# A change to a kernel

A Trainium2 kernel in raw Bass. Each change is traced through the code before it is run; then its result is given, and at the end why.

## The inputs

From the reference program:

~~~python
kernel_name = 'mk_hybrid_d1_jaxref_r8_591ad9'
~~~

The reference program's inputs, by name, type and shape:

~~~text
L0_attn_a_hidden_states: float32 [8, 512, 128]
L0_attn_a_ln_weight: float32 [128]
L0_attn_a_ln_bias: float32 [128]
L0_attn_a_k_weight: float32 [512, 128]
L0_attn_a_q_weight: float32 [512, 128]
L0_attn_a_bias: float32 [128]
L0_attn_b_w_qkv: float32 [384, 128]
L0_attn_b_w_out: float32 [128, 128]
L0_ffn_gate_w: float32 [128, 8]
L0_ffn_gate_b: float32 [8]
L0_ffn_w1: float32 [8, 128, 512]
L0_ffn_b1: float32 [8, 512]
L0_ffn_w2: float32 [8, 512, 128]
L0_ffn_b2: float32 [8, 128]
L0_ffn_ws1: float32 [128, 512]
L0_ffn_bs1: float32 [512]
L0_ffn_ws2: float32 [512, 128]
L0_ffn_bs2: float32 [128]
~~~

## The kernel

This version passes the check below. Parts that the changes do not touch are left out, as marked.

~~~python
from contextlib import ExitStack
import numpy as np
import concourse.bass as bass
from concourse import mybir
ALU = mybir.AluOpType
ACT = mybir.ActivationFunctionType
F32 = mybir.dt.float32
F16 = mybir.dt.float16
BF16 = mybir.dt.bfloat16
U32 = mybir.dt.uint32
I32 = mybir.dt.int32
AX = mybir.AxisListType
RMAX = bass.bass_isa.ReduceOp.max
P = 128
LN_EPS = 1e-5
HEADS, HEAD_DIM = 16, 8
E = 8
TPG = 4
GT = TPG * P
HB = 4
# ... lines 21 to 27 stand in the diff
    engine.wait_ge(semaphore, value)
def settle(engine, passed):
    engine.sem_inc(passed, 1)
def steps(engine, count, unroll, parts):
    most = max(lag for lag, _ in parts)
    first = unroll * (1 + -(-max(0, most - 1) // unroll)) if unroll > 2 else max(2, -(-most // 2) * 2)
    loops = max(0, (count - first) // unroll)
    def straight(s):
        for lag, part in parts:
            u = s - lag
            if 0 <= u < count:
                part(u, u // unroll, u % unroll)
    if loops < 2:
        for s in range(count + most):
            straight(s)
        return
    for s in range(first):
        straight(s)
    with engine.Fori(0, loops) as i:
        for k in range(unroll):
            for lag, part in parts:
                c = (k - lag) % unroll
                h = i + (first + k - lag - c) // unroll
                part(h * unroll + c, h, c)
    for s in range(first + loops * unroll, count + most):
        straight(s)
def build(nc, x_in, ln_w, ln_b, k_w, q_w, a_bias, w_qkv, w_out, gate_w, gate_b,
          w1, b1, w2, b2, ws1, bs1, ws2, bs2, out):
    B, S, D = x_in.shape
    NG = B * S // GT
# ... lines 58 to 72 stand in the diff
            return ctx.enter_context(nc.sbuf_tensor(name, shape, dt))
        def sem(name):
            return ctx.enter_context(nc.semaphore(name))
        X = sb("X", [P, NT, D])
        big = sb("big", [P, NA * 1024])
        w1_stage = big[:, 0:WE]
        w2_stage = big[:, WE:2 * WE]
        carved = [0]
        def carve(shape):
            n = int(np.prod(shape))
            ap = big[:, carved[0]:carved[0] + n]
            carved[0] += n
            names = "abcd"[:len(shape)]
            sizes = dict(zip(names, shape))
            return ap.rearrange(f"p ({' '.join(names)}) -> p {' '.join(names)}", **sizes)
        QT = sb("QT", [P, TOK])
        XTH = QT[:, 0:TOK // 2].bitcast(F16)
        XTL = QT[:, TOK // 2:TOK].bitcast(F16)
        W1H, W1L = sb("W1H", [P, WE], F16), sb("W1L", [P, WE], F16)
        W2H, W2L = sb("W2H", [P, WE], F16), sb("W2L", [P, WE], F16)
        KW, KT, QW = sb("KW", [P, HB, D]), sb("KT", [P, HB * P]), sb("QW", [P, HB, D])
        WQKV, WQKVT = sb("WQKV", [P, 3, D]), sb("WQKVT", [P, 3 * D])
        WO, WOT = sb("WO", [P, D]), sb("WOT", [P, D])
        GWT, GB = sb("GWT", [P, E]), sb("GB", [P, E])
        B1R, B1T = sb("B1R", [(E + 1) * HB, P]), sb("B1T", [P, (E + 1) * HB])
        B2A = sb("B2A", [E + 1, D])
        LNW, LNB = sb("LNW", [P, 1]), sb("LNB", [P, 1])
        ABIAS = sb("ABIAS", [P, D])
        ident, onesf = sb("ident", [P, P]), sb("onesf", [P, P])
        identh = sb("identh", [P, P], F16)
        onesb, before = sb("onesb", [P, P], BF16), sb("before", [P, P], BF16)
        mask = sb("mask", [P, D + HEADS])
        iota_e, region_of = sb("iota_e", [P, TPG, E]), sb("region_of", [P, TPG, E])
        unit_no = sb("unit_no", [P, UNITS])
# ... lines 107 to 111 left out
        S1, S2, SH = scl[:, 0:1], scl[:, 1:2], scl[:, 2:3]
        INV1, INV2 = scl[:, 3:4], scl[:, 4:5]
# ... lines 114 to 118 left out
        PB = sb("PB", [P, 2, HB, GT])
        quarters = PB[:].rearrange("p r b t -> p (r b t)")
        XN = quarters[:, 0:2 * GT].rearrange("p (r t d) -> p r t d", r=2, t=TPG)
        XTF = quarters[:, 2 * GT:4 * GT].rearrange("p (r t) -> p r t", r=2)
        YSQ = quarters[:, 4 * GT:6 * GT].rearrange("p (r t) -> p r t", r=2)
        RN = quarters[:, 6 * GT:8 * GT].rearrange("p (r t) -> p r t", r=2)
        SC, RR = sb("SC", [P, 4, 1024]), sb("RR", [P, 4, 1024])
        SS, RX = sb("SS", [P, 2, TPG]), sb("RX", [P, 2, TPG])
# ... lines 127 to 134 stand in the diff
        IXF = sb("IXF", [P, 2, TPG, 2])
        DD, TH = sb("DD", [P, 2, TPG]), sb("TH", [P, 2, TPG])
        GW = sb("GW", [P, NT, 2])
        OH = sb("OH", [P, 2, 2, TPG, E])
        PM = sb("PM", [P, 2, TPG, E], BF16)
        RUN = sb("RUN", [P, 2, TPG, E], BF16)
        CB, CB2 = sb("CB", [P, 2, TPG, E + 1]), carve([2, 2, TPG, E])
        CT = sb("CT", [E + 1, 2, TPG, P])
        PS2, SLT = carve([2, TPG, E]), carve([2, 2, TPG, E])
        SLF = sb("SLF", [P, 2, TPG, 2])
        SLQ = sb("SLQ", [P, 2, TPG, 2], U32)
        CN, CNI, NTI = sb("CN", [P, E]), sb("CNI", [P, E], I32), sb("NTI", [P, E], I32)
# ... lines 147 to 159 stand in the diff
        KVM = carve([2, D + HEADS])
# ... lines 161 to 167 stand in the diff
        a_read = [sem(f"a_read{i}") for i in range(2)]
        b_read = [sem(f"b_read{i}") for i in range(2)]
        c_read = [sem(f"c_read{i}") for i in range(2)]
        per = NG // 2
        half_units = UNITS // 2
        USES = [("setup", (0, 0), (1, 1), (1, 0)),
                ("query", (0, 0), (per, per), (per, per)),
                ("score", (NA // 2, NA // 2), (0, 0), (0, 0)),
                ("value", (0, 0), (0, 0), (per, per))]
        for layer in range(2):
# ... lines 178 to 192 left out
        names = """x_loaded kw_loaded small_loaded w1_loaded w2_loaded consts_made
# ... lines 194 to 200 left out
            x_bias scattered0 scattered1 h1_ready gelu_done hh_ready hl_ready y_ready x_shared
            cnt_ready table_step table_ready pads_made pads_stored
            xg_loaded0 xg_loaded1 xg_loaded2 xg_loaded3 tr_ready xt2_ready rh_ready rgelu_done rhh_ready
            rhl_ready ro_ready yt_ready dst_ready result_stored0 result_stored1 result_stored2 result_stored3 yg_loaded0 yg_loaded1 x_moe1 x_moe
# ... lines 205 to 211 stand in the diff
        result_stored = [s[f"result_stored{i}"] for i in range(4)]
# ... lines 213 to 218 stand in the diff
            sp.dma_start(X[:, 0:NT // 2, :], x_view[:, 0:NT // 2, :]).then_inc(s["x_loaded"], 16)
            sp.dma_start(X[:, NT // 2:NT, :], x_view[:, NT // 2:NT, :]).then_inc(s["x_loaded"], 16)
            sp.dma_start(KW[:], k_w.rearrange("(b p) d -> p b d", p=P)).then_inc(s["kw_loaded"], 16)
            small = [(LNW[:], ln_w.unsqueeze(1)), (LNB[:], ln_b.unsqueeze(1)),
# ... lines 223 to 225 left out
                     (B1R[0:E * HB, :], b1.rearrange("e (h p) -> (e h) p", p=P)),
                     (B1R[E * HB:(E + 1) * HB, :], bs1.rearrange("(h p) -> h p", p=P)),
                     (B2A[0:E, :], b2), (B2A[E:E + 1, :], bs2.rearrange("(a d) -> a d", a=1))]
            for dst, src in small:
                sp.dma_start(dst, src).then_inc(s["small_loaded"], 16)
            assert len(small) == 12
            sp.dma_start(w1_stage[:, 0:E * HB * P].rearrange("p (e n) -> p e n", e=E),
                         w1.rearrange("e d n -> d e n")).then_inc(s["w1_loaded"], 16)
            sp.dma_start(w1_stage[:, E * HB * P:WE], ws1).then_inc(s["w1_loaded"], 16)
            sp.dma_start(w2_stage[:, 0:E * HB * P].rearrange("p (e h d) -> p e h d", e=E, h=HB),
                         w2.rearrange("e (h p) d -> p e h d", p=P)).then_inc(s["w2_loaded"], 16)
            sp.dma_start(w2_stage[:, E * HB * P:WE].rearrange("p (h d) -> p h d", h=HB),
                         ws2.rearrange("(h p) d -> p h d", p=P)).then_inc(s["w2_loaded"], 16)
            for layer in range(2):
# ... lines 240 to 251 stand in the diff
                def load_rows(u, h, k):
# ... lines 253 to 263 stand in the diff
                                 results_view[:, bass.ds(g * TPG, TPG), :]).then_inc(yg_loaded[k], 16)
                steps(sp, NG, 2, [(0, load_results)])
            def store(g, h, k):
                sp.wait_ge(s["x_moe"], NG + 1 + g)
                sp.dma_start(out_view[:, bass.ds(g * TPG, TPG), :],
                             X[:, bass.ds(g * TPG, TPG), :]).then_inc(s["stored"], 16)
            steps(sp, NG, 2, [(0, store)])
            sp.wait_ge(s["stored"], 16 * NG)
        @block.gpsimd
        def _(pool):
            made = [0]
            def const(ins):
                made[0] += 1
                ins.then_inc(s["consts_made"], 1)
# ... lines 278 to 282 left out
            const(pool.affine_select(out=ident[:], in_=ident[:], compare_op=ALU.not_equal, fill=1.0,
                                     base=0, pattern=[[-1, P]], channel_multiplier=1))
# ... lines 285 to 287 left out
            const(pool.affine_select(out=before[:], in_=onesb[:], compare_op=ALU.is_gt, fill=0.0,
                                     base=0, pattern=[[1, P]], channel_multiplier=-1))
            heads = mask[:, 0:D].rearrange("p (h e) -> p h e", h=HEADS)
            const(pool.memset(mask[:], 1.0))
            for view, inner in ((heads, [[0, HEAD_DIM]]), (mask[:, D:D + HEADS], [])):
                const(pool.affine_select(out=view, in_=view, compare_op=ALU.is_ge, fill=0.0, base=0,
                                         pattern=[[-HEAD_DIM, HEADS]] + inner, channel_multiplier=1))
                const(pool.affine_select(out=view, in_=view, compare_op=ALU.is_ge, fill=0.0,
                                         base=HEAD_DIM - 1, pattern=[[HEAD_DIM, HEADS]] + inner,
# ... lines 297 to 308 left out
            def chain(ins):
                powers[0] += 1
                ins.then_inc(s["idle"], 1)
                pool.wait_ge(s["idle"], powers[0])
            pool.wait_ge(s["k_squares"], HB)
            chain(pool.tensor_scalar(kss[:], kss[:], 1e-24, None, ALU.max))
            power(krs[:], kss[:], HB).then_inc(s["k_rs"], 1)
            def rs_a(g, h, k):
# ... lines 317 to 320 left out
                def step(ins, n):
                    ins.then_inc(s["rs_a"], 1)
                    if n < 6:
                        pool.wait_ge(s["rs_a"], m + n)
# ... lines 325 to 339 left out
            def add_bias(g, h, k):
                pool.wait_ge(s["xn_a"], TPG * (g + 1))
                pool.tensor_tensor(out=X[:, bass.ds(g * TPG, TPG), :], in0=X[:, bass.ds(g * TPG, TPG), :],
                                   in1=ABIAS[:].unsqueeze(1).to_broadcast([P, TPG, D]),
                                   op=ALU.add).then_inc(s["bias_added"], 1)
            pool.wait_ge(s["small_loaded"], 16 * 12)
            steps(pool, NG, 2, [(0, add_bias)])
            def x_scale(g, h, k):
# ... lines 348 to 350 left out
                pool.tensor_scalar(RX[:, k, :], SS[:, k, :], float((1e-12 * (np.pi / 2) ** 9) ** 2), None,
                                   ALU.max).then_inc(s["rx_ready"], 1)
                pool.wait_ge(s["rx_ready"], g * 2 + 1)
                power(RX[:, k, :], RX[:, k, :], TPG).then_inc(s["rx_ready"], 1)
            steps(pool, NG, 2, [(0, x_scale)])
# ... lines 356 to 362 stand in the diff
                    pool.wait_ge(s["x_moe"], 1)
                    pool.memset(VF[:, :, :, D:D + 1], 1.0).then_inc(s["ones_made"], 1)
                    def rs_lin(g, h, k):
                        pool.wait_ge(s["l_mv"], TPG * (g + 1))
                        wait(pool, s["l_xn"], TPG * (g - 1))
                        settle(pool, s["pool_passed"])
                        pool.tensor_scalar(RS[:, k, :], MV[:, k, :, 1], LN_EPS, None,
                                           ALU.add).then_inc(s["l_rs"], 1)
# ... lines 371 to 373 left out
                def rs_gate(g, h, k):
# ... lines 375 to 378 left out
                    pool.tensor_scalar(RS[:, k, :], MV[:, k, :, 1], LN_EPS, None,
                                       ALU.add).then_inc(s["rs_done"], 1)
                    pool.wait_ge(s["rs_done"], n * 2 + 1)
                    power(RS[:, k, :], RS[:, k, :], TPG).then_inc(s["rs_done"], 1)
                def scatter(g, h, k):
# ... lines 384 to 387 left out
                    for t in range(TPG):
                        for c in range(2):
                            pool.indirect_dma_start(
                                routed, bass.IndirectOffsetOnAxis(ap=SLQ[:, k, t, c:c + 1], axis=0),
                                XHL[:, k, t, c, :], None).then_inc(scattered[k], 16)
                steps(pool, NG, 2, [(3, scatter), (0, rs_gate)])
                def store_results(u, h, k):
                    n = layer * UNITS + u
# ... lines 396 to 404 stand in the diff
            act.wait_ge(s["kw_loaded"], 16)
            for b in range(HB):
                act.activation(junk[:, b, :], KW[:, b, :], ACT.Square,
                               accum_out=kss[:, b:b + 1]).then_inc(s["k_squares"], 1)
            def query_affine(g, h, k):
# ... lines 410 to 412 left out
                act.activation(YSQ[:, k, :], PBk[k][:], ACT.Square, scale=LNW[:],
                               bias=LNB[:]).then_inc(s["ysq_a"], 1)
                act.activation(QT[:, bass.ds(g * GT, GT)], PBk[k][:], ACT.Identity, scale=LNW[:],
                               bias=LNB[:]).then_inc(b_read[k], 1)
            def query_norm(g, h, k):
                act.wait_ge(s["norm_a"], g + 1)
                wait(act, s["qt_a"], g - 1)
                act.activation(RN[:, k, :], PC[k][:], ACT.Abs_reciprocal_sqrt,
                               bias=tiny[:]).then_inc(c_read[k], 1)
            act.wait_ge(s["consts_made"], CONSTS)
            steps(act, NG, 2, [(1, query_norm), (0, query_affine)])
            act.wait_ge(s["scales_made"], SCALE_STEPS)
            act.wait_ge(s["w1_loaded"], 32)
            act.activation(W1H[:], w1_stage, ACT.Copy, scale=S1).then_inc(s["w_hi"], 1)
            act.wait_ge(s["w2_loaded"], 32)
            act.activation(W2H[:], w2_stage, ACT.Copy, scale=S2).then_inc(s["w_hi"], 1)
            def root(n, h, k):
# ... lines 430 to 435 left out
                act.activation(RR[:, k, :], u, ACT.Abs_reciprocal_sqrt, scale=-1.0,
                               bias=1.0).then_inc(s["r_ready"], 1)
            def half_angle(n, h, k):
                act.wait_ge(s["c_ready"], n + 1)
                act.activation(RR[:, k, :], RR[:, k, :], ACT.Square, scale=-1.0,
                               bias=1.0).then_inc(s["w_ready"], 1)
# ... lines 442 to 445 left out
            def angle(n, h, k):
# ... lines 447 to 452 left out
                act.activation(SC[:, k, :], RR[:, k, :], ACT.Square,
                               bias=quarter[:]).then_inc(s["sq_ready"], 1)
# ... lines 455 to 470 left out
            for layer in range(2):
                if layer:
# ... lines 473 to 481 left out
                    def lin_turn_out(g, h, k):
                        act.wait_ge(s["l_ot"], g + 1)
                        wait(act, s["l_fin"], g - 1)
                        act.activation(OT[:, k, :], PBk[k][:], ACT.Copy).then_inc(b_read[k], 1)
                    def lin_turn_x(g, h, k):
                        act.wait_ge(s["l_xt"], g + 1)
                        wait(act, s["l_kv_ready"], g - 1)
                        act.activation(XTF[:, k, :], PBk[k][:], ACT.Copy).then_inc(b_read[k], 1)
                    steps(act, NG, 2, [(2, lin_exp), (3, lin_turn_out), (1, lin_turn_x)])
                def turn(g, h, k):
# ... lines 492 to 494 left out
                    act.activation(XTF[:, k, :], PBk[k][:], ACT.Copy).then_inc(s["xtf_ready"], 1)
                    wait(act, s["h1_ready"], layer * NA)
                    if layer == 0:
                        act.wait_ge(s["s_ready"], NA)
                        settle(act, s["act_passed"])
                    act.activation(XTH[:, bass.ds(g * GT, GT)], PBk[k][:], ACT.Copy,
                                   scale=X_SCALE).then_inc(s["xth_ready"], 1)
                def soften(g, h, k):
# ... lines 503 to 505 left out
                    act.activation(TH[:, k, :], DD[:, k, :], ACT.Tanh, scale=0.5).then_inc(s["th_ready"], 1)
# ... lines 507 to 513 left out
                def shared_gelu(n, h, k):
                    m = layer * NA + n
                    act.wait_ge(s["h1_ready"], m + 1)
                    wait(act, s["hl_ready"], m - 3)
                    for b in range(2):
                        col = E * HB + 2 * (k % 2) + b
                        ins = act.activation(HF[:, k, b * GT:(b + 1) * GT], PA[k % 2][:, b * GT:(b + 1) * GT],
                                             ACT.Gelu, scale=INV1, bias=B1T[:, col:col + 1])
                    ins.then_inc(a_read[k % 2], 1)
                wait(act, s["hl_ready"], layer * NA)
                wait(act, s["rhl_ready"], layer * UNITS)
# ... lines 525 to 537 stand in the diff
                steps(act, UNITS, 4, [(0, routed_gelu)])
        @block.tensor
        def _(pe):
            pe.wait_ge(s["consts_made"], CONSTS)
            pe.wait_ge(s["k_normed"], HB)
            for b in range(HB):
                last = pe.transpose(PBk[0][:, b * P:(b + 1) * P], KW[:, b, :], ident[:])
            last.then_inc(s["setup_t"], 1)
# ... lines 546 to 548 left out
            pe.transpose(PBk[1][:, 3 * P:4 * P], WO[:], ident[:]).then_inc(s["setup_t"], 1)
            nb = (E + 1) * HB
            pe.transpose(PC[0][:, 0:nb], B1R[:], ident[0:nb, 0:nb]).then_inc(s["setup_t"], 1)
            def query_turn(g, h, k):
                pe.wait_ge(s["xn_a"], TPG * (g + 1))
                wait(pe, b_read[k], used("B", "query", k) + h)
                for t in range(TPG):
                    last = pe.transpose(PBk[k][:, t * P:(t + 1) * P], XN[:, k, t, :], ident[:])
                last.then_inc(s["yt_a"], 1)
            def query_sum(g, h, k):
                pe.wait_ge(s["ysq_a"], g + 1)
                wait(pe, c_read[k], used("C", "query", k) + h)
                pe.matmul(PC[k][:], onesf[:], YSQ[:, k, :]).then_inc(s["norm_a"], 1)
            steps(pe, NG, 2, [(1, query_sum), (0, query_turn)])
            def score(n, h, k):
# ... lines 564 to 566 left out
                for b in range(2):
                    blk = 2 * (k % 2) + b
                    last = pe.matmul(PA[k % 2][:, b * GT:(b + 1) * GT], KT[:, blk * P:(blk + 1) * P],
                                     QT[:, bass.ds(g * GT, GT)])
                last.then_inc(s["s_ready"], 1)
            pe.wait_ge(b_read[0], 1)
            steps(pe, NA, 4, [(0, score)])
            def value(n, h, k):
# ... lines 575 to 579 left out
                for t in range(TPG):
                    for b in range(HB):
                        last = pe.matmul(PC[slot][:, t * D:(t + 1) * D], PB[:, slot, b, t * P:(t + 1) * P],
                                         QW[:, b, :], start=(b == 0), stop=(b == HB - 1))
                last.then_inc(s["o_ready"], 1)
            steps(pe, NA, 4, [(0, value)])
            for layer in range(2):
                if layer:
                    part = "linear"
                    def lin_qkv(g, h, k):
# ... lines 590 to 593 left out
                        for t in range(TPG):
                            last = pe.matmul(PA[k][:, t * 2 * D:(t + 1) * 2 * D],
                                             XTF[:, k, t * P:(t + 1) * P], WQKVT[:, D:3 * D])
                        last.then_inc(s["l_kv_ready"], 1)
                    def lin_state(g, h, k):
                        pe.wait_ge(a_read[k], read("A", part, k, 2 * h))
                        wait(pe, b_read[k], used("B", part, k) + 3 * h + 1)
                        for t in range(TPG):
                            last = pe.matmul(PBk[k][:, 0:D + 1], KF[:, k, t, :], VF[:, k, t, :],
# ... lines 603 to 634 left out
                def turn(g, h, k):
# ... lines 636 to 638 left out
                    for t in range(TPG):
                        last = pe.transpose(PBk[k][:, t * P:(t + 1) * P], XN[:, k, t, :], ident[:])
                    last.then_inc(s["xt_ready"], 1)
                def gate(g, h, k):
# ... lines 643 to 645 left out
                    for t in range(TPG):
                        last = pe.matmul(PC[k][:, t * E:(t + 1) * E], XTF[:, k, t * P:(t + 1) * P], GWT[:])
                    last.then_inc(s["gate_ready"], 1)
                def place(g, h, k):
# ... lines 650 to 658 left out
                    for t in range(TPG):
                        last = pe.transpose(PC[k][0:E + 1, t * P:(t + 1) * P], CB[:, k, t, :], ident[:])
                    last.then_inc(s["cbt_ready"], 1)
                    pe.wait_ge(c_read[k], read("C", gp, k, 4 * h + 2))
                    for t in range(TPG):
                        last = pe.matmul(PC[k][:, t * D:(t + 1) * D], CT[:, k, t, :], B2A[:])
                    last.then_inc(s["bias_ready"], 1)
                steps(pe, NG, 2, [(3, place), (2, gate), (1, turn)])
                wait(pe, b_read[0], used("B", f"count{layer}", 0))
                pe.wait_ge(s["run_ready"], (layer + 1) * NG)
                pe.matmul(PBk[0][:, 0:E], onesb[:], RUN[:, 0, 0, :]).then_inc(s["cnt_ready"], 1)
                sp_ = f"shared{layer}"
                def shared_up(n, h, k):
                    g, m = 2 * h + k // 2, layer * NA + n
                    pe.wait_ge(b_read[k // 2], read("B", gp, k // 2, h))
                    wait(pe, a_read[k % 2], used("A", sp_, k % 2) + 2 * h + k // 2)
                    for b in range(2):
                        c = (E * HB + 2 * (k % 2) + b) * P
                        o = PA[k % 2][:, b * GT:(b + 1) * GT]
                        xh, xl = XTH[:, bass.ds(g * GT, GT)], XTL[:, bass.ds(g * GT, GT)]
                        pe.matmul(o, W1H[:, c:c + P], xh, start=True, stop=False)
                        pe.matmul(o, W1H[:, c:c + P], xl, start=False, stop=False)
                        last = pe.matmul(o, W1L[:, c:c + P], xh, start=False, stop=True)
                    last.then_inc(s["h1_ready"], 1)
                def shared_down(n, h, k):
# ... lines 684 to 688 left out
                    for t in range(TPG):
                        o = PC[slot][:, t * D:(t + 1) * D]
                        for b in range(HB):
                            c = (E * HB + b) * P
                            hh, hl = HH[:, slot, b, t * P:(t + 1) * P], HL[:, slot, b, t * P:(t + 1) * P]
                            pe.matmul(o, hh, W2H[:, c:c + P], start=(b == 0), stop=False)
                            pe.matmul(o, hh, W2L[:, c:c + P], start=False, stop=False)
                            last = pe.matmul(o, hl, W2H[:, c:c + P], start=False, stop=(b == HB - 1))
                    last.then_inc(s["y_ready"], 1)
                pe.wait_ge(s["w_split"], 2)
                steps(pe, NA, 4, [(0, shared_up), (2, shared_down)])
                rp = f"routed{layer}"
# ... lines 701 to 739 stand in the diff
            def stats_a(g, h, k):
                wait(dve, s["mv_a"], TPG * (g - 1))
                for t in range(TPG):
                    dve.bn_stats(BN[:, k, t, :], X[:, bass.ds(g * TPG + t, 1), :].rearrange(
# ... lines 744 to 767 left out
            dve.tensor_copy(KT[:], PBk[0][:]).then_inc(b_read[0], 1)
            dve.wait_ge(s["setup_t"], 2)
            dve.tensor_copy(WOT[:], PBk[1][:, 3 * P:4 * P]).then_inc(s["dve_setup"], 1)
            dve.tensor_copy(WQKVT[:], PBk[1][:, 0:3 * P]).then_inc(b_read[1], 1)
            dve.wait_ge(s["setup_t"], 3)
            dve.tensor_copy(B1T[:], PC[0][:, 0:(E + 1) * HB]).then_inc(c_read[0], 1)
            dve.wait_ge(s["x_loaded"], 32)
            dve.wait_ge(s["consts_made"], CONSTS)
# ... lines 776 to 787 left out
            def scale(ins):
# ... lines 789 to 844 left out
            for layer in range(2):
# ... lines 846 to 1015 left out
                def places(g, h, k):
                    n = layer * NG + g
                    dve.wait_ge(s["pos_ready"], n + 1)
                    dve.tensor_tensor(PS2[:, k, :, :], PC[k][:, 0:TPG * E].rearrange("p (t e) -> p t e", t=TPG),
                                      region_of[:], ALU.add).then_inc(c_read[k], 1)
# ... lines 1021 to 1025 left out
                    for c in range(2):
                        dve.tensor_reduce(SLF[:, k, :, c], SLT[:, k, c, :, :], AX.X,
                                          ALU.add).then_inc(s["slf_ready"], 1)
# ... lines 1029 to 1031 left out
                def add_bias(g, h, k):
                    n = layer * NG + g
                    dve.wait_ge(s["bias_ready"], n + 1)
                    dve.tensor_tensor(X[:, xg(g), :], PC[k][:].rearrange("p (t d) -> p t d", t=TPG),
                                      X[:, xg(g), :], ALU.add).then_inc(c_read[k], 1)
# ... lines 1037 to 1041 left out
                def shared_split(n, h, k):
# ... lines 1043 to 1048 left out
                    dve.tensor_scalar(HH[:, slot, b, :], hf, SH, None, ALU.mult).then_inc(s["hh_ready"], 1)
# ... lines 1050 to 1052 left out
                def shared_add(n, h, k):
# ... lines 1054 to 1058 left out
                    dve.scalar_tensor_tensor(X[:, xg(g), :], PC[slot][:].rearrange("p (t d) -> p t d", t=TPG),
                                             INV2, X[:, xg(g), :], ALU.mult, ALU.add).then_inc(c_read[slot], 1)
                def table():
                    n = [layer * TABLE_STEPS]
                    def step(ins):
                        n[0] += 1
                        ins.then_inc(s["table_step"], 1)
                        dve.wait_ge(s["table_step"], n[0])
                    one = slice(0, 1)
# ... lines 1068 to 1093 stand in the diff
                table()
                steps(dve, NA, 4, [(3, shared_add), (0, shared_split)])
                def routed_copy(u, h, k):
                    m = layer * UNITS + u
# ... lines 1098 to 1125 stand in the diff
                    dve.wait_ge(c_read[k], read("C", sp_, k, h))
                    for t in range(TPG):
                        row = X[:, bass.ds(g * TPG + t, 1), :].rearrange("p a d -> p (a d)")
                        for c in range(2):
                            gate = GW[:, bass.ds(g * TPG + t, 1), c]
                            y = YG[:, k, (2 * t + c) * D:(2 * t + c + 1) * D]
                            ins = dve.scalar_tensor_tensor(row, y, gate, row, ALU.mult, ALU.add)
                            if c == 0:
                                ins.then_inc(s["x_moe1"], 1)
                                dve.wait_ge(s["x_moe1"], TPG * n + t + 1)
                    ins.then_inc(s["x_moe"], 1)
# ... lines 1137 to 1156 left out
~~~

## The check

Each version is built for the chip and then run in the instruction-level simulator with its race detector on. The run must end, and the outputs must be finite and agree with the reference within bounds. A version can fail by a data race, a semaphore race, a deadlock, NaN or inf, wrong values, a read of memory that it has not written, or a refusal by the build. The simulator fills memory that was never written with NaN and refuses most reads of bytes that still belong to an earlier tile. The race detector takes semaphore waits and drains, with what follows from them, as order. Queue order serves between TensorE's matmuls and transposes, except in the row-tile case below; on another engine it does not order a compute instruction's write after an earlier compute instruction's read, whatever the distance. It also counts as data races, when nothing orders them, two engines on one PSUM bank and 32-partition quadrant, reads included; two matmuls from different row tiles of one tiling mode into one bank and quadrant; and two Pool instructions in which different Q7 cores both read or both write the same 16 partitions, the cores being counted from each operand's start partition. A wait on an engine's compute instruction covers its earlier compute instructions. Most reads of SBUF or PSUM bytes last written under another tensor's name are refused, padding included.

## Change 1, to the kernel above

~~~diff
--- before.py
+++ after.py
@@ -21,7 +21,8 @@
 X_SCALE = 1024.0
 ROW = 2 * P + 2
 QUARTER_PI = float(np.pi / 4)
-RING_SLOTS = 2
+RS_TILES = 2
+RU = RS_TILES * P
 def wait(engine, semaphore, value):
     if isinstance(value, int) and value <= 0:
         return
@@ -58,15 +59,15 @@
     NT = NG * TPG
     TOK = NT * P
     assert D == P and S == GT
-    REGION = TOK + P
-    UNITS = (2 * TOK + E * (P - 1)) // P + 1
+    REGION = TOK + RU
+    UNITS = (2 * TOK + E * (RU - 1)) // RU
     UNITS = -(-UNITS // 4) * 4
-    SPARE = UNITS - 2 * TOK // P
+    SPARE = UNITS - 2 * TOK // RU
     PADS = E + SPARE
     NA = 2 * NG
     WE = (E + 1) * HB * P
-    routed = nc.dram_tensor("routed_rows", [E * REGION + SPARE * P, ROW], F16).ap()
-    results = nc.dram_tensor("expert_results", [2 * TOK + PADS * P, D], F32).ap()
+    routed = nc.dram_tensor("routed_rows", [E * REGION + SPARE * RU, ROW], F16).ap()
+    results = nc.dram_tensor("expert_results", [2 * TOK + PADS * RU, D], F32).ap()
     ctx = ExitStack()
     with ctx:
         def sb(name, shape, dt=F32):
@@ -127,8 +128,10 @@
         junk = sb("junk", [P, TPG, D])
         XHL = carve([2 * TPG * ROW]).bitcast(F16).rearrange("p (r t c n) -> p r t c n", r=2, t=TPG, c=2)
         HF = SC
+        parts_at = carved[0]
         HH = carve([2 * HB * GT // 2]).bitcast(F16).rearrange("p (r b t) -> p r b t", r=2, b=HB)
         HL = carve([2 * HB * GT // 2]).bitcast(F16).rearrange("p (r b t) -> p r b t", r=2, b=HB)
+        HHF, HLF = HH.rearrange("p r b t -> p r (b t)"), HL.rearrange("p r b t -> p r (b t)")
         LG = sb("LG", [P, 2, TPG, E])
         MX = sb("MX", [P, 2, TPG, 8])
         IX = sb("IX", [P, 2, TPG, 8], U32)
@@ -147,13 +150,17 @@
         PADF, PADI = sb("PADF", [P, E]), sb("PADI", [P, E], I32)
         NTF, CUM, JUMP = sb("NTF", [P, E]), sb("CUM", [P, E]), sb("JUMP", [P, E])
         UE, UR, UM = sb("UE", [P, UNITS]), sb("UR", [P, UNITS]), sb("UM", [P, UNITS])
-        UEI, URI = sb("UEI", [P, UNITS], I32), sb("URI", [P, UNITS], I32)
-        pad_rows = carve([PADS * ROW // 2]).bitcast(F16).rearrange("p (e n) -> p e n", e=PADS)
-        XG = carve([2 * ROW]).bitcast(F16).rearrange("p (r n) -> p r n", r=4)
-        XT2 = sb("XT2", [P, 2, 2, P], F16)
-        YT = carve([4, D])
-        DST = sb("DST", [P, 4, 1], U32)
+        URI = sb("URI", [P, UNITS], I32)
+        UW, UB = sb("UW", [P, UNITS], I32), sb("UB", [P, UNITS], I32)
+        pad_rows = carve([PADS * RS_TILES * ROW // 2]).bitcast(F16).rearrange("p (e r n) -> p e r n",
+                                                                              e=PADS, r=RS_TILES)
+        XG = carve([4 * ROW]).bitcast(F16).rearrange("p (u r n) -> p u r n", u=4, r=RS_TILES)
+        XT2 = carve([2 * RU]).bitcast(F16).rearrange("p (u c t) -> p u c t", u=2, c=2)
+        YT = carve([4, RS_TILES, D])
+        DST = sb("DST", [P, 4, RS_TILES], U32)
         YG = RR[:, 0:2, :]
+        assert carved[0] <= NA * 1024, carved[0]
+        carved[0] = parts_at
         QF, KF = carve([2, GT]), carve([2, TPG, D])
         QM, KM = YSQ, RN
         VF = carve([2, TPG, D + 1])
@@ -161,7 +168,7 @@
         NRM, RNR = carve([2, TPG, HEADS]), carve([2, TPG, HEADS])
         OB2 = carve([2, TPG, D])
         OT = carve([2, GT])
-        assert carved[0] <= NA * 1024
+        assert carved[0] <= NA * 1024, carved[0]
         PA = [ctx.enter_context(nc.psum_tensor(f"PA{i}", [P, 1024], F32)) for i in range(2)]
         PBk = [ctx.enter_context(nc.psum_tensor(f"PB{i}", [P, 512], F32)) for i in range(2)]
         PC = [ctx.enter_context(nc.psum_tensor(f"PC{i}", [P, 512], F32)) for i in range(2)]
@@ -205,7 +212,7 @@
             l_bn l_mv l_rs l_xn l_xt l_xtf l_q_ready l_kv_ready l_qm l_km l_qe l_ke l_qf l_kf l_vf
             l_state l_kvm l_out l_nrm l_rnr l_ob l_ot l_otc l_fin x_lin stored idle""".split()
         s = {n: sem(n) for n in names}
-        CONSTS, SCALE_STEPS, TABLE_STEPS = 21, 8, 34
+        CONSTS, SCALE_STEPS, TABLE_STEPS = 21, 8, 35
         xg_loaded = [s[f"xg_loaded{i}"] for i in range(4)]
         yg_loaded = [s[f"yg_loaded{i}"] for i in range(2)]
         scattered = [s[f"scattered{i}"] for i in range(2)]
@@ -213,6 +220,10 @@
         x_view = x_in.rearrange("b (t p) d -> p (b t) d", p=P)
         out_view = out.rearrange("b (t p) d -> p (b t) d", p=P)
         results_view = results[0:2 * TOK, :].rearrange("(t p k) d -> p t (k d)", p=P, k=2)
+        def table_value(engine_type, table, u, stride):
+            return nc.values_load(table[0:1, bass.ds(u, 1)], engines=[engine_type], min_val=0,
+                                  max_val=(E - 1) * stride,
+                                  skip_runtime_bounds_check_because="the table's experts are clamped")
         block = ctx.enter_context(nc.Block())
         @block.sync
         def _(sp):
@@ -240,12 +251,14 @@
                 sp.wait_ge(s["table_ready"], layer + 1)
                 sp.wait_ge(s["pads_made"], 2)
                 for e in range(E):
-                    row = sp.value_load(PADI[0:1, e:e + 1], min_val=0, max_val=E * REGION - P)
-                    sp.dma_start(routed[bass.ds(row, P), :], pad_rows[:, e, :]).then_inc(s["pads_stored"], 16)
+                    row = sp.value_load(PADI[0:1, e:e + 1], min_val=0, max_val=E * REGION - RU)
+                    sp.dma_start(routed[bass.ds(row, RU), :].rearrange("(r p) n -> p r n", p=P),
+                                 pad_rows[:, e, :, :]).then_inc(s["pads_stored"], 16)
                 if layer == 0:
                     for t in range(SPARE):
-                        r0 = E * REGION + t * P
-                        sp.dma_start(routed[r0:r0 + P, :], pad_rows[:, E + t, :]).then_inc(s["pads_stored"], 16)
+                        r0 = E * REGION + t * RU
+                        sp.dma_start(routed[r0:r0 + RU, :].rearrange("(r p) n -> p r n", p=P),
+                                     pad_rows[:, E + t, :, :]).then_inc(s["pads_stored"], 16)
                 sp.wait_ge(s["pads_stored"], 16 * (E * (layer + 1) + SPARE))
                 for k in range(2):
                     sp.wait_ge(scattered[k], 16 * NT * (layer + 1))
@@ -253,11 +266,12 @@
                     wait(sp, s["tr_ready"], layer * UNITS + u - 3)
                     wait(sp, s["dst_ready"], layer * UNITS + u - 3)
                     row = sp.value_load(URI[0:1, bass.ds(u, 1)], min_val=0,
-                                        max_val=E * REGION + (SPARE - 1) * P)
-                    sp.dma_start(XG[:, k, :], routed[bass.ds(row, P), :]).then_inc(xg_loaded[k], 16)
+                                        max_val=E * REGION + (SPARE - 1) * RU)
+                    sp.dma_start(XG[:, k, :, :],
+                                 routed[bass.ds(row, RU), :].rearrange("(r p) n -> p r n", p=P)).then_inc(xg_loaded[k], 16)
                 steps(sp, UNITS, 4, [(0, load_rows)])
                 for k in range(4):
-                    sp.wait_ge(result_stored[k], 16 * (UNITS // 4) * (layer + 1))
+                    sp.wait_ge(result_stored[k], 16 * RS_TILES * (UNITS // 4) * (layer + 1))
                 def load_results(g, h, k):
                     wait(sp, s["x_moe"], layer * NG + g - 1)
                     sp.dma_start(YG[:, k, :].rearrange("p (t c) -> p t c", t=TPG),
@@ -356,7 +370,8 @@
             pool.wait_ge(s["at_ready"], NA)
             pool.memset(pad_rows[:], 0.0).then_inc(s["pads_made"], 1)
             pool.wait_ge(s["pads_made"], 1)
-            pool.iota(pad_rows[:, :, 2 * P:ROW].bitcast(I32), pattern=[[P, PADS], [0, 1]], base=2 * TOK,
+            pool.iota(pad_rows[:, :, :, 2 * P:ROW].bitcast(I32),
+                      pattern=[[RU, PADS], [P, RS_TILES], [0, 1]], base=2 * TOK,
                       channel_multiplier=1).then_inc(s["pads_made"], 1)
             for layer in range(2):
                 if layer:
@@ -396,9 +411,10 @@
                     pool.wait_ge(c_read[k % 2], read("C", f"routed{layer}", k % 2, 2 * h + k // 2))
                     pool.wait_ge(s["dst_ready"], n + 1)
                     settle(pool, s["pool_passed"])
-                    pool.indirect_dma_start(
-                        results, bass.IndirectOffsetOnAxis(ap=DST[:, k, :], axis=0),
-                        YT[:, k, :], None).then_inc(result_stored[k], 16)
+                    for r in range(RS_TILES):
+                        pool.indirect_dma_start(
+                            results, bass.IndirectOffsetOnAxis(ap=DST[:, k, r:r + 1], axis=0),
+                            YT[:, k, r, :], None).then_inc(result_stored[k], 16)
                 steps(pool, UNITS, 4, [(0, store_results)])
         @block.scalar
         def _(act):
@@ -525,13 +541,13 @@
                 steps(act, NA, 4, [(0, shared_gelu)])
                 def routed_gelu(u, h, k):
                     m = layer * UNITS + u
-                    e = act.value_load(UEI[0:1, bass.ds(u, 1)], min_val=0, max_val=E - 1)
+                    b1_at = table_value(mybir.EngineType.Activation, UB, u, HB)
                     act.wait_ge(s["rh_ready"], m + 1)
                     wait(act, s["rhl_ready"], m - 3)
                     settle(act, s["act_passed"])
                     for b in range(HB):
-                        ins = act.activation(HF[:, k, b * P:(b + 1) * P], PA[k % 2][:, b * P:(b + 1) * P],
-                                             ACT.Gelu, scale=INV1, bias=B1T[:, bass.ds(e * HB + b, 1)])
+                        ins = act.activation(HF[:, k, b * RU:(b + 1) * RU], PA[k % 2][:, b * RU:(b + 1) * RU],
+                                             ACT.Gelu, scale=INV1, bias=B1T[:, bass.ds(b1_at + b, 1)])
                     ins.then_inc(a_read[k % 2], 1)
                 act.wait_ge(s["table_ready"], layer + 1)
                 act.wait_ge(s["hl_ready"], (layer + 1) * NA)
@@ -701,39 +717,41 @@
                 def routed_turn(u, h, k):
                     pe.wait_ge(xg_loaded[k], 16 * (layer * (UNITS // 4) + h + 1))
                     wait(pe, b_read[k % 2], used("B", rp, k % 2) + 2 * h + k // 2)
-                    t16 = PBk[k % 2][:, 0:P].bitcast(F16)
+                    t16 = PBk[k % 2][:, 0:RU].bitcast(F16)
                     for c in range(2):
-                        last = pe.transpose(t16[:, c * P:(c + 1) * P], XG[:, k, c * P:(c + 1) * P], identh[:])
+                        for r in range(RS_TILES):
+                            o = c * RU + r * P
+                            last = pe.transpose(t16[:, o:o + P], XG[:, k, r, c * P:(c + 1) * P], identh[:])
                     last.then_inc(s["tr_ready"], 1)
                 def routed_up(u, h, k):
-                    e = pe.value_load(UEI[0:1, bass.ds(u, 1)], min_val=0, max_val=E - 1)
+                    w_at = table_value(mybir.EngineType.PE, UW, u, HB * P)
                     pe.wait_ge(b_read[k % 2], read("B", rp, k % 2, 2 * h + k // 2))
                     wait(pe, a_read[k % 2], used("A", rp, k % 2) + 2 * h + k // 2)
                     xh, xl = XT2[:, k % 2, 0, :], XT2[:, k % 2, 1, :]
                     for b in range(HB):
-                        o = PA[k % 2][:, b * P:(b + 1) * P]
-                        wh = W1H[:, bass.ds(e * (HB * P) + b * P, P)]
-                        pe.matmul(o, wh, xh, start=True, stop=False)
-                        pe.matmul(o, wh, xl, start=False, stop=False)
-                        last = pe.matmul(o, W1L[:, bass.ds(e * (HB * P) + b * P, P)], xh,
-                                         start=False, stop=True)
+                        o = PA[k % 2][:, b * RU:(b + 1) * RU]
+                        at = bass.ds(w_at + b * P, P)
+                        pe.matmul(o, W1H[:, at], xh, start=True, stop=False)
+                        pe.matmul(o, W1H[:, at], xl, start=False, stop=False)
+                        last = pe.matmul(o, W1L[:, at], xh, start=False, stop=True)
                     last.then_inc(s["rh_ready"], 1)
                 def routed_down(u, h, k):
                     m = layer * UNITS + u
-                    e = pe.value_load(UEI[0:1, bass.ds(u, 1)], min_val=0, max_val=E - 1)
+                    w_at = table_value(mybir.EngineType.PE, UW, u, HB * P)
                     pe.wait_ge(s["rhl_ready"], m + 1)
                     wait(pe, c_read[k % 2], used("C", rp, k % 2) + 2 * h + k // 2)
-                    o = PC[k % 2][:, 0:D]
-                    for b in range(HB):
-                        hh, hl = HH[:, k % 2, 0, b * P:(b + 1) * P], HL[:, k % 2, 0, b * P:(b + 1) * P]
-                        w2h = W2H[:, bass.ds(e * (HB * P) + b * P, P)]
-                        pe.matmul(o, hh, w2h, start=(b == 0), stop=False)
-                        pe.matmul(o, hl, w2h, start=False, stop=False)
-                        last = pe.matmul(o, hh, W2L[:, bass.ds(e * (HB * P) + b * P, P)],
-                                         start=False, stop=(b == HB - 1))
+                    for r in range(RS_TILES):
+                        o = PC[k % 2][:, r * D:(r + 1) * D]
+                        for b in range(HB):
+                            rows = slice(b * RU + r * P, b * RU + (r + 1) * P)
+                            hh, hl = HHF[:, k % 2, rows], HLF[:, k % 2, rows]
+                            at = bass.ds(w_at + b * P, P)
+                            pe.matmul(o, hh, W2H[:, at], start=(b == 0), stop=False)
+                            pe.matmul(o, hl, W2H[:, at], start=False, stop=False)
+                            last = pe.matmul(o, hh, W2L[:, at], start=False, stop=(b == HB - 1))
                     last.then_inc(s["ro_ready"], 1)
                 pe.wait_ge(s["table_ready"], layer + 1)
-                steps(pe, UNITS, 4, [(1, routed_up), (0, routed_turn), (3, routed_down)])
+                steps(pe, UNITS, 4, [(0, routed_turn), (1, routed_up), (3, routed_down)])
         @block.vector
         def _(dve):
             xg = lambda g: bass.ds(g * TPG, TPG)
@@ -1068,26 +1086,27 @@
                     dve.wait_ge(s["cnt_ready"], layer + 1)
                     dve.tensor_copy(CN[:], PBk[0][:, 0:E]).then_inc(b_read[0], 1)
                     dve.wait_ge(b_read[0], read("B", f"count{layer}", 0, 0))
-                    step(dve.tensor_scalar(CNI[one], CN[one], float(P - 1), None, ALU.add))
+                    step(dve.tensor_scalar(CNI[one], CN[one], float(RU - 1), None, ALU.add))
                     step(dve.tensor_tensor(PADF[one], CN[one], region_of[one, 0, :], ALU.add))
                     if layer:
                         dve.wait_ge(s["pads_stored"], 16 * (E * layer + SPARE))
                         for k in range(4):
-                            dve.wait_ge(result_stored[k], 16 * (UNITS // 4) * layer)
+                            dve.wait_ge(result_stored[k], 16 * RS_TILES * (UNITS // 4) * layer)
                     step(dve.tensor_copy(PADI[one], PADF[one]))
-                    step(dve.tensor_scalar(NTI[one], CNI[one], 7, None, ALU.logical_shift_right))
+                    step(dve.tensor_scalar(NTI[one], CNI[one], RU.bit_length() - 1, None, ALU.logical_shift_right))
                     step(dve.tensor_copy(NTF[one], NTI[one]))
                     step(dve.tensor_tensor_scan(CUM[one], onesf[one, 0:E], NTF[one], 0.0, ALU.mult, ALU.add))
-                    step(dve.tensor_scalar(JUMP[one], NTF[one], float(-P), float(REGION), ALU.mult, ALU.add))
+                    step(dve.tensor_scalar(JUMP[one], NTF[one], float(-RU), float(REGION), ALU.mult, ALU.add))
                     step(dve.memset(UE[one], 0.0))
-                    step(dve.tensor_scalar(UR[one], unit_no[one], float(P), None, ALU.mult))
+                    step(dve.tensor_scalar(UR[one], unit_no[one], float(RU), None, ALU.mult))
                     for e in range(E):
                         step(dve.scalar_tensor_tensor(UE[one], unit_no[one], CUM[one, e:e + 1], UE[one],
                                                       ALU.is_ge, ALU.add))
                         step(dve.tensor_scalar(UM[one], unit_no[one], CUM[one, e:e + 1], None, ALU.is_ge))
                         step(dve.scalar_tensor_tensor(UR[one], UM[one], JUMP[one, e:e + 1], UR[one],
                                                       ALU.mult, ALU.add))
-                    step(dve.tensor_scalar(UEI[one], UE[one], float(E - 1), None, ALU.min))
+                    step(dve.tensor_scalar(UW[one], UE[one], float(E - 1), float(HB * P), ALU.min, ALU.mult))
+                    step(dve.tensor_scalar(UB[one], UE[one], float(E - 1), float(HB), ALU.min, ALU.mult))
                     assert n[0] == (layer + 1) * TABLE_STEPS
                     dve.tensor_copy(URI[one], UR[one]).then_inc(s["table_ready"], 1)
                 wait(dve, s["rhl_ready"], layer * UNITS)
@@ -1098,28 +1117,28 @@
                     dve.wait_ge(s["tr_ready"], m + 1)
                     wait(dve, s["rh_ready"], m - 1)
                     dve.tensor_copy(XT2[:, k % 2, :, :].rearrange("p c t -> p (c t)"),
-                                    PBk[k % 2][:, 0:P].bitcast(F16)).then_inc(b_read[k % 2], 1)
+                                    PBk[k % 2][:, 0:RU].bitcast(F16)).then_inc(b_read[k % 2], 1)
                 def routed_dest(u, h, k):
                     m = layer * UNITS + u
                     dve.wait_ge(xg_loaded[k], 16 * (layer * (UNITS // 4) + h + 1))
-                    wait(dve, result_stored[k], 16 * (layer * (UNITS // 4) + h))
-                    dve.tensor_copy(DST[:, k, :], XG[:, k, 2 * P:ROW].bitcast(U32)).then_inc(s["dst_ready"], 1)
+                    wait(dve, result_stored[k], 16 * RS_TILES * (layer * (UNITS // 4) + h))
+                    dve.tensor_copy(DST[:, k, :], XG[:, k, :, 2 * P:ROW].bitcast(U32).rearrange("p r n -> p (r n)")).then_inc(s["dst_ready"], 1)
                 def routed_split(u, h, k):
                     m = layer * UNITS + u
                     dve.wait_ge(a_read[k % 2], read("A", rp, k % 2, 2 * h + k // 2))
                     wait(dve, s["ro_ready"], m - 1)
-                    dve.tensor_scalar(HH[:, k % 2, 0, :], HF[:, k, 0:GT], SH, None,
+                    dve.tensor_scalar(HHF[:, k % 2, 0:HB * RU], HF[:, k, 0:HB * RU], SH, None,
                                       ALU.mult).then_inc(s["rhh_ready"], 1)
                     dve.wait_ge(s["rhh_ready"], m + 1)
-                    dve.scalar_tensor_tensor(HL[:, k % 2, 0, :], HF[:, k, 0:GT], SH, HH[:, k % 2, 0, :],
+                    dve.scalar_tensor_tensor(HLF[:, k % 2, 0:HB * RU], HF[:, k, 0:HB * RU], SH, HHF[:, k % 2, 0:HB * RU],
                                              ALU.mult, ALU.subtract).then_inc(s["rhl_ready"], 1)
                 def routed_out(u, h, k):
                     m = layer * UNITS + u
                     dve.wait_ge(s["ro_ready"], m + 1)
-                    wait(dve, result_stored[k], 16 * (layer * (UNITS // 4) + h))
-                    dve.tensor_scalar(YT[:, k, :], PC[k % 2][:, 0:D], INV2, None,
+                    wait(dve, result_stored[k], 16 * RS_TILES * (layer * (UNITS // 4) + h))
+                    dve.tensor_scalar(YT[:, k, :, :].rearrange("p r d -> p (r d)"), PC[k % 2][:, 0:RS_TILES * D], INV2, None,
                                       ALU.mult).then_inc(c_read[k % 2], 1)
-                steps(dve, UNITS, 4, [(1, routed_split), (0, routed_copy), (0, routed_dest), (3, routed_out)])
+                steps(dve, UNITS, 4, [(0, routed_copy), (2, routed_split), (4, routed_out), (2, routed_dest)])
                 def combine(g, h, k):
                     n = layer * NG + g
                     dve.wait_ge(yg_loaded[k], 16 * (layer * NG // 2 + h + 1))
~~~

### Trace

1. Hunks in order.
 - RING_SLOTS becomes RS_TILES=2, RU=256.
 - REGION, UNITS, SPARE and the two DRAM tensors are sized by RU.
 - parts_at is saved before HH; HHF/HLF views are added.
 - UEI is dropped; UW and UB are added. pad_rows, XG, YT and DST double per unit, and XT2 moves into `big`. An assert is added, then `carved[0] = parts_at`, so QF..OT start again at HH.
 - TABLE_STEPS goes to 35; table_value is added.
 - SP: pad stores, row loads and result_stored totals. Pool: iota and two scatters per unit.
 - ACT: gelu over RU columns with b1_at. PE: turn, up and down over 256 rows, in a new order.
 - DVE: table arithmetic, XT2, DST, HH/HL and YT widths, and new lags.

2. Sizes. TOK=512B and 2*TOK/RU=4B. UNITS = (1024B+2040)//256 = 4B+7, rounded up to 4B+8, so SPARE=8 and PADS=16. The old carve from HH on, in fp32 words, was 4096 + 320 (CB2, PS2, SLT) + 2064 + 516 + 512 + 5672 = 13180; with XHL (2064) it is 15244. The passing assert against 2048B implies B≥8. The new first part from HH is 4096+320+4128+1032+512+1024 = 11112, with XHL 13176. It fits unless the unseen earlier carves exceed what the old total already allowed.

3. PSUM. `PBk[k % 2][:, 0:RU].bitcast(F16)` holds 512 fp16, and offsets c*256+r*128 end at 512. PA takes b*256 up to 1024: blocks 0,1 in one bank and 2,3 in the next. Each block's three-matmul group finishes before the next one's start clears the bank's bits, so no open sum is lost. PC has r=0 complete over four b before r=1 starts in the same bank; the finished data survives, since only bits are cleared. HF[:, k, 0:1024] fills an SC row exactly. HHF rows have 2048 columns, of which 1024 are used.

4. Does the new order deadlock? At PE step s: turn(s), up(s-1), down(s-3). At DVE step s: copy(s), split(s-2), out(s-4), dest(s-2).
 - turn(s) needs copy(s-2), done at DVE step s-2.
 - split(s-2) needs gelu(s-2), hence up(s-2) at PE step s-1; its `s["ro_ready"], m - 1` needs down(s-4), also PE step s-1, which needs split(s-4) from DVE step s-2.
 - out(s-4) needs down(s-4). down(s-3) needs out(s-5), from DVE step s-1.
 - load_rows(u) needs dest(u-4), from DVE step u-2. dest(s-2) needs the stores of unit s-6, whose out ran at DVE step s-2.
 First trips: s=0 runs turn and copy; s=1 up(0); s=2 split(0), dest(0); s=3 down(0); s=4 out(0). Straight steps cover first=8, then the loop, then the tail to UNITS+4. No cycle appears.

5. Could result_stored be met by mixed increments? Each unit adds 32 to slot k. dest and out wait for 32 per earlier use of the slot, so only one pair is in flight and only its full total meets the wait. SP's final wait, 32*(UNITS//4)*(layer+1), agrees.

6. Table count. One step became two, giving 35 for the old 34. The shift is RU.bit_length()-1 = 8. UW = min(UE,7)*512 and UB = min(UE,7)*4 are exact integers within max_val, and UW+b*128+128 stays inside W1H's first E blocks. All are written before `table_ready`. HH, HL, XT2 reuse across units is held by ro_ready m-1 and rh_ready m-1.

7. The aliasing: what does `carved[0] = parts_at` place on what? Offsets count from parts_at. First layout: HH 0-2048, HL 2048-4096, CB2 4096-4224, PS2 4224-4288, SLT 4288-4416, pad_rows 4416-8544, XG 8544-9576, XT2 to 10088, YT to 11112. Second layout: QF 0-1024, KF 1024-2048, VF 2048-3080, KVM 3080-3368, NRM/RNR to 3624, OB2 3624-4648, OT 4648-5672. So OB2's end and all of OT lie on pad_rows 4416-5672: 1256 words, at 258 words per pad. Pads 0 to 3 are fully covered, pad 4 mostly.

8. Is pad_rows dead by then? Pool writes it once, before `for layer in range(2)`: the memset and iota raise pads_made to 2. SP waits only `pads_made, 2`, and inside its layer loop runs `for e in range(E)` storing `pad_rows[:, e, :, :]` in both layers. Only the spare pads are limited to layer 0. Layer 1's linear phase runs `act.activation(OT[:, k, :], PBk[k][:], ACT.Copy)` and fills OB2 before layer 1's table_ready. Could Pool refill the pads in layer 1? The omitted lines 371 to 373 sit between rs_lin's first operation and rs_gate, where its power step and steps call belong; no printed line refills, and pads_made is awaited at 2 only. The pads are live and overwritten.

9. Is that overlap a race? Layer 0's pad reads complete before row loads, results and x_moe, which precede the linear phase. Layer 1's stores follow table_ready, reached after the linear phase. The accesses are ordered; the contents are what is wrong. The same chain orders the HH/HL reuse by QF, KF and VF.

10. Consequence. In layer 1, `pad_rows[:, 0, :, :]` for expert 0 holds fp32 attention output viewed as fp16. The low halves are mantissa bits; about one in 32 has all five fp16 exponent bits set, meaning NaN or inf. Across 128 partitions and over a hundred words some are practically certain. SP stores them in `routed`; the last unit of expert 0 loads them into XG unless its count is a multiple of 256; then the transpose, XT2, the matmul and Gelu carry them.

11. The destination words `XG[:, k, :, 2 * P:ROW]` of those rows are fp32 bit patterns, around 1e9 as integers, against 1024B+4096 rows of results. The Pool scatter would go out of bounds, but it comes after out, four DVE steps past the copy. The NaN values are met earlier: in the pad DMA or the transpose/copy.

12. Weighing. The clobbered pad rows are certain on every schedule. Non-finite fp16 values should appear first; an out-of-bounds scatter is next if the values are let through. Plain wrong values are the remote third. The forecast is failure by NaN or inf on the way.

Verdict before the run: it produces NaN or inf (chance of passing: 4 in 100).

### Result

The version produced NaN or inf.

~~~text
NonfiniteError: big has 1090 nan elements, 1.6503149224806204%
~~~

## Trying a fix

Steps 7 to 10 found this fault. The message's 1.6503 per cent makes 66048 elements, 128 partitions of 516: one `pad_rows[:, e, :, :]`, RS_TILES * ROW fp16. Its 1090 NaN are OB2 or OT words. The pads need words beyond the second layout's end at 5672.

~~~diff
--- before.py
+++ after.py
@@ -153,9 +153,9 @@
         URI = sb("URI", [P, UNITS], I32)
         UW, UB = sb("UW", [P, UNITS], I32), sb("UB", [P, UNITS], I32)
-        pad_rows = carve([PADS * RS_TILES * ROW // 2]).bitcast(F16).rearrange("p (e r n) -> p e r n",
-                                                                              e=PADS, r=RS_TILES)
         XG = carve([4 * ROW]).bitcast(F16).rearrange("p (u r n) -> p u r n", u=4, r=RS_TILES)
         XT2 = carve([2 * RU]).bitcast(F16).rearrange("p (u c t) -> p u c t", u=2, c=2)
         YT = carve([4, RS_TILES, D])
+        pad_rows = carve([PADS * RS_TILES * ROW // 2]).bitcast(F16).rearrange("p (e r n) -> p e r n",
+                                                                              e=PADS, r=RS_TILES)
         DST = sb("DST", [P, 4, RS_TILES], U32)
         YG = RR[:, 0:2, :]
~~~

With XG, XT2 and YT carved first, the pads move to 6984-11112, clear of the second layout's end at 5672, and the total stays 11112. OT now shares words with XG and part of XT2, which every unit rewrites; result_stored, x_moe and table_ready order those phases. The remaining risk is a reuse in the left-out linear code, or a fault in layer 1 that the NaN hid. Chance of passing: 85 in 100.

The patched version passed the check.

The pass bears out that the pad contents were the fault, and the patch, not run on a chip, cures it and gives up nothing of the change. "The pads need words beyond the second layout's end" is too strong: words before `parts_at` would serve too. Besides `OT`, the tail of `OB2`, 4416 to 4648, now shares words with `XG`. How the linear phase orders that reuse rests partly on left-out lines.

## Why change 1 failed

The rule comes from the code: bytes that are filled once and read again in layer 1 cannot share space with the linear scratch. Before the change `carved[0]` was never rewound, so no two carved buffers shared words. A chip would likely be harmed as well: the pads' destination words become fp32 patterns, so the filler rows carry destination indices far out of bounds of `results`. That is not run.

The trace in hindsight. Step 7 decided it by adding up both layouts, and step 8 by finding that the stores run in both layers against one fill. Both hold on recount, save that step 8's "awaited at 2 only" fits SP alone: Pool itself waits for 1 between the memset and the iota, which is no refill.

Step 8 rests partly on omitted lines 371 to 373, where a refill could have stood; the non-finite result speaks against one. Step 10's one in 32 of the low halves predicts about 1032 NaN or inf values in a whole pad of 66048 elements, close to the 1090 found. Step 11 left the place open between the pad DMA and the transpose or copy; the element count rules out a single transpose or copy. The row load into `XG[:, k, :, :]` has as many elements, but it reads them from `routed`, not from `big`, which favours the pad DMA. The message names no instruction.

The out-of-bounds scatter is gone in the patched version, since the pads keep their iota. Its pass also agrees with the trace on PSUM groups, lags, semaphore totals and the table count.

To carry over. When a change rewinds a carve offset so that two phases share space, compare the word ranges of both layouts and check each overlapped buffer for contents written before the other phase and read after it with no refill between, such as a fill made once before the layer loop.
